# Ordering of the Pool-initialised constants against the Vector engine's sort setup in the four-layer GNN kernel

A Trainium2 kernel in raw Bass, reviewed for correctness before it was run.

## The reference

~~~python
import numpy as np
import jax
import jax.numpy as jnp
def _softmax(x, axis=-1):
    return jax.nn.softmax(x, axis=axis)
def _gelu(x):
    return jax.nn.gelu(x, approximate=True)
def _silu(x):
    return jax.nn.silu(x)
def _sigmoid(x):
    return jax.nn.sigmoid(x)
def _layernorm(x, axis=-1, eps=1e-05):
    m = jnp.mean(x, axis=axis, keepdims=True)
    v = jnp.var(x, axis=axis, keepdims=True)
    return (x - m) / jnp.sqrt(v + eps)
def _scatter_add(tgt, idx, src, axis=0):
    return tgt.at[idx].add(src)
def _segment_sum(src, seg, n):
    return jax.ops.segment_sum(src, seg, n)
kernel_name = 'mk_gnn_preln_d4_gnn_r8_d6eeb2'
def setup_inputs(seed: int=0):
    np.random.seed(seed)
    _w = jnp.asarray
    def _rec_inputs():
        import jax
        import jax.numpy as jnp
        _gk = jax.random.key(seed)
        x = -8.776e-05 + 1 * jax.random.normal(jax.random.fold_in(_gk, 1), (1250, 512), jnp.float32)
        _s = jax.random.randint(jax.random.fold_in(_gk, 2), (10000,), 0, 1250, jnp.int32)
        _d = jax.random.randint(jax.random.fold_in(_gk, 3), (10000,), 0, 1250, jnp.int32)
        _loop = jnp.arange(1250, dtype=jnp.int32)
        src = jnp.concatenate([_s, _d, _loop])
        dst = jnp.concatenate([_d, _s, _loop])
        _o = jnp.argsort(dst, stable=True)
        src = src[_o]
        dst = dst[_o]
        edge_attr_128 = 0.000283511 + 1.00007 * jax.random.normal(jax.random.fold_in(_gk, 13), (21250, 128), jnp.float32)
        edge_weight = jax.random.uniform(jax.random.fold_in(_gk, 15), (21250,), jnp.float32, 0.0, 0.999998)
        edge_weight1 = jax.random.uniform(jax.random.fold_in(_gk, 16), (21250, 1), jnp.float32, 0.0, 0.999994)
        return (x, src, dst, edge_attr_128, edge_weight, edge_weight1)
    x, src, dst, edge_attr_128, edge_weight, edge_weight1 = _rec_inputs()
    def _L0_gnn_setup():
        import jax, jax.numpy as jnp
        import numpy as np
        N_NODES = 1250
        N_EDGES = 20000
        IN_DIM = 512
        OUT_DIM = 512
        LN_EPS = 1e-05
        key = jax.random.key(seed)
        k_x, k_src, k_ws, k_wn = jax.random.split(key, 4)
        x = jax.random.normal(k_x, (N_NODES, IN_DIM), dtype=jnp.float32)
        edge_src = jax.random.randint(k_src, (N_EDGES,), 0, N_NODES, dtype=jnp.int32)
        edge_dst = jnp.repeat(jnp.arange(N_NODES, dtype=jnp.int32), N_EDGES // N_NODES)
        deg = jnp.full((N_NODES,), float(N_EDGES // N_NODES), dtype=jnp.float32)
        scale = 1.0 / np.sqrt(IN_DIM)
        W_self = jax.random.normal(k_ws, (OUT_DIM, IN_DIM), dtype=jnp.float32) * scale
        W_neigh = jax.random.normal(k_wn, (OUT_DIM, IN_DIM), dtype=jnp.float32) * scale
        bias = jnp.zeros((OUT_DIM,), dtype=jnp.float32)
        gamma = jnp.ones((OUT_DIM,), dtype=jnp.float32)
        beta = jnp.zeros((OUT_DIM,), dtype=jnp.float32)
        return {'x': x, 'edge_src': edge_src, 'edge_dst': edge_dst, 'deg': deg, 'W_self': W_self, 'W_neigh': W_neigh, 'bias': bias, 'gamma': gamma, 'beta': beta}
    _L0_gnn_all = _L0_gnn_setup()
    _L0_gnn_in = {k: v for k, v in _L0_gnn_all.items() if k in ('W_self', 'W_neigh', 'bias', 'gamma', 'beta')}
    del _L0_gnn_all
    def _L1_gnn_setup():
        import jax, jax.numpy as jnp
        import numpy as np
        EPS = 1e-12
        def _gcn_conv(x, W, b, src, dst, w, n_nodes):
            h = x @ W
            deg = jax.ops.segment_sum(w, dst, num_segments=n_nodes)
            dinv = jnp.where(deg > 0, jax.lax.rsqrt(deg), 0.0)
            norm = dinv[src] * w * dinv[dst]
            out = jax.ops.segment_sum(h[src] * norm[:, None], dst, num_segments=n_nodes)
            return out + b
        key = jax.random.key(seed)
        ks = jax.random.split(key, 6)
        N, E, F_in, F_hid, F_out = (6250, 50000, 512, 256, 512)
        node_features = jax.random.normal(ks[0], (N, F_in), dtype=jnp.float32)
        node_features = node_features / jnp.linalg.norm(node_features, axis=-1, keepdims=True)
        edge_index = jax.random.randint(ks[1], (2, E), 0, N, dtype=jnp.int64)
        edge_weight = jax.random.uniform(ks[2], (E,), dtype=jnp.float32)
        W1 = jax.random.normal(ks[3], (F_in, F_hid), dtype=jnp.float32) / np.sqrt(F_in)
        b1 = jnp.zeros((F_hid,), dtype=jnp.float32)
        W2 = jax.random.normal(ks[4], (F_hid, F_out), dtype=jnp.float32) / np.sqrt(F_hid)
        b2 = jnp.zeros((F_out,), dtype=jnp.float32)
        return {'node_features': node_features, 'edge_index': edge_index, 'edge_weight': edge_weight, 'W1': W1, 'b1': b1, 'W2': W2, 'b2': b2}
    _L1_gnn_all = _L1_gnn_setup()
    _L1_gnn_in = {k: v for k, v in _L1_gnn_all.items() if k in ('W1', 'b1', 'W2', 'b2')}
    del _L1_gnn_all
    def _L2_gnn_setup():
        import jax, jax.numpy as jnp
        import numpy as np
        N, E = (1250, 18750)
        HD, ED = (512, 128)
        BN_EPS = 1e-05
        key = jax.random.key(seed)
        ks = jax.random.split(key, 16)
        s = 0.02
        return {'h': jax.random.normal(ks[0], (N, HD), jnp.float32), 'edge_index': jax.random.randint(ks[1], (2, E), 0, N, jnp.int32), 'edge_attr': jax.random.normal(ks[2], (E, ED), jnp.float32), 'W1': jax.random.normal(ks[3], (HD, HD + ED), jnp.float32) * s, 'b1': jnp.zeros((HD,), jnp.float32), 'W2': jax.random.normal(ks[4], (HD, HD), jnp.float32) * s, 'b2': jnp.zeros((HD,), jnp.float32), 'W_ih': jax.random.normal(ks[5], (3 * HD, HD), jnp.float32) * s, 'W_hh': jax.random.normal(ks[6], (3 * HD, HD), jnp.float32) * s, 'b_ih': jnp.zeros((3 * HD,), jnp.float32), 'b_hh': jnp.zeros((3 * HD,), jnp.float32), 'gamma': jnp.ones((HD,), jnp.float32), 'beta': jnp.zeros((HD,), jnp.float32), 'run_mean': jnp.zeros((HD,), jnp.float32), 'run_var': jnp.ones((HD,), jnp.float32)}
    _L2_gnn_all = _L2_gnn_setup()
    _L2_gnn_in = {k: v for k, v in _L2_gnn_all.items() if k in ('W1', 'b1', 'W2', 'b2', 'W_ih', 'W_hh', 'b_ih', 'b_hh', 'gamma', 'beta', 'run_mean', 'run_var')}
    del _L2_gnn_all
    def _L3_gnn_setup():
        import jax, jax.numpy as jnp
        import numpy as np
        N_NODES = 6250
        N_EDGES = 20000
        D_IN = 512
        D_OUT = 512
        key = jax.random.key(seed)
        k1, k2, k3, k4, k5, k6 = jax.random.split(key, 6)
        feature = jax.random.normal(k1, (N_NODES, D_IN), dtype=jnp.float32)
        edge_w = jax.random.uniform(k2, (N_EDGES, 1), dtype=jnp.float32)
        W = jax.random.normal(k3, (D_OUT, D_IN), dtype=jnp.float32) / np.sqrt(D_IN)
        b = jax.random.normal(k4, (D_OUT,), dtype=jnp.float32) * 0.01
        src = jax.random.randint(k5, (N_EDGES,), 0, N_NODES, dtype=jnp.int32)
        dst = jax.random.randint(k6, (N_EDGES,), 0, N_NODES, dtype=jnp.int32)
        return {'feature': feature, 'edge_w': edge_w, 'W': W, 'b': b, 'src': src, 'dst': dst}
    _L3_gnn_all = _L3_gnn_setup()
    _L3_gnn_in = {k: v for k, v in _L3_gnn_all.items() if k in ('W', 'b')}
    del _L3_gnn_all
    return {'x': x, 'src': src, 'dst': dst, 'edge_attr_128': edge_attr_128, 'edge_weight': edge_weight, 'edge_weight1': edge_weight1, 'L0_gnn_W_self': _L0_gnn_in['W_self'], 'L0_gnn_W_neigh': _L0_gnn_in['W_neigh'], 'L0_gnn_bias': _L0_gnn_in['bias'], 'L0_gnn_gamma': _L0_gnn_in['gamma'], 'L0_gnn_beta': _L0_gnn_in['beta'], 'L1_gnn_W1': _L1_gnn_in['W1'], 'L1_gnn_b1': _L1_gnn_in['b1'], 'L1_gnn_W2': _L1_gnn_in['W2'], 'L1_gnn_b2': _L1_gnn_in['b2'], 'L2_gnn_W1': _L2_gnn_in['W1'], 'L2_gnn_b1': _L2_gnn_in['b1'], 'L2_gnn_W2': _L2_gnn_in['W2'], 'L2_gnn_b2': _L2_gnn_in['b2'], 'L2_gnn_W_ih': _L2_gnn_in['W_ih'], 'L2_gnn_W_hh': _L2_gnn_in['W_hh'], 'L2_gnn_b_ih': _L2_gnn_in['b_ih'], 'L2_gnn_b_hh': _L2_gnn_in['b_hh'], 'L2_gnn_gamma': _L2_gnn_in['gamma'], 'L2_gnn_beta': _L2_gnn_in['beta'], 'L2_gnn_run_mean': _L2_gnn_in['run_mean'], 'L2_gnn_run_var': _L2_gnn_in['run_var'], 'L3_gnn_W': _L3_gnn_in['W'], 'L3_gnn_b': _L3_gnn_in['b']}
def reference(x, src, dst, edge_attr_128, edge_weight, edge_weight1, L0_gnn_W_self, L0_gnn_W_neigh, L0_gnn_bias, L0_gnn_gamma, L0_gnn_beta, L1_gnn_W1, L1_gnn_b1, L1_gnn_W2, L1_gnn_b2, L2_gnn_W1, L2_gnn_b1, L2_gnn_W2, L2_gnn_b2, L2_gnn_W_ih, L2_gnn_W_hh, L2_gnn_b_ih, L2_gnn_b_hh, L2_gnn_gamma, L2_gnn_beta, L2_gnn_run_mean, L2_gnn_run_var, L3_gnn_W, L3_gnn_b):
    import jax
    import jax.numpy as jnp
    def _L0_gnn_ref(x, edge_src, edge_dst, deg, W_self, W_neigh, bias, gamma, beta):
        import jax, jax.numpy as jnp
        import numpy as np
        N_NODES = 1250
        N_EDGES = 20000
        IN_DIM = 512
        OUT_DIM = 512
        LN_EPS = 1e-05
        n = x.shape[0]
        h_self = jnp.einsum('nd,od->no', x, W_self)
        neigh_sum = jax.ops.segment_sum(x[edge_src], edge_dst, num_segments=n)
        neigh_mean = neigh_sum / jnp.maximum(deg, 1.0)[:, None]
        h_neigh = jnp.einsum('nd,od->no', neigh_mean, W_neigh)
        h = h_self + h_neigh + bias
        mu = jnp.mean(h, axis=-1, keepdims=True)
        var = jnp.mean(jnp.square(h - mu), axis=-1, keepdims=True)
        h = (h - mu) * jax.lax.rsqrt(var + LN_EPS)
        return h * gamma + beta
    def _L1_gnn_ref(node_features, edge_index, edge_weight, W1, b1, W2, b2):
        import jax, jax.numpy as jnp
        import numpy as np
        EPS = 1e-12
        def _gcn_conv(x, W, b, src, dst, w, n_nodes):
            h = x @ W
            deg = jax.ops.segment_sum(w, dst, num_segments=n_nodes)
            dinv = jnp.where(deg > 0, jax.lax.rsqrt(deg), 0.0)
            norm = dinv[src] * w * dinv[dst]
            out = jax.ops.segment_sum(h[src] * norm[:, None], dst, num_segments=n_nodes)
            return out + b
        N = node_features.shape[0]
        loop = jnp.arange(N, dtype=edge_index.dtype)
        src = jnp.concatenate([edge_index[0], loop])
        dst = jnp.concatenate([edge_index[1], loop])
        w = jnp.concatenate([edge_weight, jnp.ones((N,), dtype=edge_weight.dtype)])
        x = _gcn_conv(node_features, W1, b1, src, dst, w, N)
        x = jax.nn.relu(x)
        x = _gcn_conv(x, W2, b2, src, dst, w, N)
        nrm = jnp.linalg.norm(x, axis=-1, keepdims=True)
        return x / jnp.maximum(nrm, EPS)
    def _L2_gnn_ref(h, edge_index, edge_attr, W1, b1, W2, b2, W_ih, W_hh, b_ih, b_hh, gamma, beta, run_mean, run_var):
        import jax, jax.numpy as jnp
        import numpy as np
        N, E = (1250, 18750)
        HD, ED = (512, 128)
        BN_EPS = 1e-05
        src, dst = (edge_index[0], edge_index[1])
        m_in = jnp.concatenate([h[src], edge_attr], axis=1)
        m = jax.nn.relu(m_in @ W1.T + b1) @ W2.T + b2
        agg = jax.ops.segment_sum(m, dst, num_segments=h.shape[0])
        gi = agg @ W_ih.T + b_ih
        gh = h @ W_hh.T + b_hh
        i_r, i_z, i_n = jnp.split(gi, 3, axis=1)
        h_r, h_z, h_n = jnp.split(gh, 3, axis=1)
        r = jax.nn.sigmoid(i_r + h_r)
        z = jax.nn.sigmoid(i_z + h_z)
        n = jnp.tanh(i_n + r * h_n)
        h_new = (1.0 - z) * n + z * h
        bn = gamma * (h_new - run_mean) * jax.lax.rsqrt(run_var + BN_EPS) + beta
        return h + bn
    def _L3_gnn_ref(feature, edge_w, W, b, src, dst):
        import jax, jax.numpy as jnp
        import numpy as np
        N_NODES = 6250
        N_EDGES = 20000
        D_IN = 512
        D_OUT = 512
        m = feature[src] * edge_w
        agg = jax.ops.segment_sum(m, dst, num_segments=feature.shape[0])
        return agg @ W.T + b
    edge_index = jnp.stack([src, dst])
    deg = jnp.maximum(jax.ops.segment_sum(jnp.ones(dst.shape, jnp.float32), dst, num_segments=1250), 1.0)
    h = jnp.maximum(_layernorm(x, axis=-1), 0.0)
    x = x + _L0_gnn_ref(h, src, dst, deg, L0_gnn_W_self, L0_gnn_W_neigh, L0_gnn_bias, L0_gnn_gamma, L0_gnn_beta)
    h = jnp.maximum(_layernorm(x, axis=-1), 0.0)
    x = x + _L1_gnn_ref(h, edge_index, edge_weight, L1_gnn_W1, L1_gnn_b1, L1_gnn_W2, L1_gnn_b2)
    h = jnp.maximum(_layernorm(x, axis=-1), 0.0)
    x = x + _L2_gnn_ref(h, edge_index, edge_attr_128, L2_gnn_W1, L2_gnn_b1, L2_gnn_W2, L2_gnn_b2, L2_gnn_W_ih, L2_gnn_W_hh, L2_gnn_b_ih, L2_gnn_b_hh, L2_gnn_gamma, L2_gnn_beta, L2_gnn_run_mean, L2_gnn_run_var)
    h = jnp.maximum(_layernorm(x, axis=-1), 0.0)
    x = x + _L3_gnn_ref(h, edge_weight1, L3_gnn_W, L3_gnn_b, src, dst)
    return x
_drawn_inputs = setup_inputs
def setup_inputs(seed=0):
    import zlib
    import numpy as np
    out = dict(_drawn_inputs(seed))
    spreads = {'L0_gnn_bias': (0.0, 0.1),
     'L0_gnn_gamma': (1.0, 0.2),
     'L0_gnn_beta': (0.0, 0.1),
     'L1_gnn_b1': (0.0, 2.0),
     'L1_gnn_b2': (0.0, 2.0),
     'L2_gnn_b1': (0.0, 0.287),
     'L2_gnn_b2': (0.0, 0.1),
     'L2_gnn_b_ih': (0.0, 0.462),
     'L2_gnn_b_hh': (0.0, 0.746),
     'L2_gnn_gamma': (1.0, 0.2),
     'L2_gnn_beta': (0.0, 0.1),
     'L2_gnn_run_mean': (0.0, 0.1),
     'L2_gnn_run_var': (1.0, 0.562)}
    factors = {'edge_attr_128': 4.786,
     'edge_weight': 64.0,
     'L3_gnn_b': 34.344,
     'L1_gnn_W1': 6.128,
     'L1_gnn_W2': 2.891}
    for name, (base, spread) in spreads.items():
        noise = np.random.default_rng([zlib.crc32(name.encode()), seed]).standard_normal(out[name].shape)
        drawn = base * np.exp(spread * noise) if base else spread * noise
        out[name] = jnp.asarray(drawn.astype(out[name].dtype))
    for name, factor in factors.items():
        out[name] = (out[name] * factor).astype(out[name].dtype)
    return out
~~~

## The kernel before

This version failed with a data race:

~~~text
RaceCondition: Single-core race (core 0)
WRITE(arena) without proper synchronization with prior op WRITE(arena) which is Pool instruction #19, but this WRITE is only synchronized with Pool instructions through #11.
Prior Instruction I-508 :  PL Memset out=[dt.bfloat16@arena_set+27902:[[81920, 128], [1, 101]]] mode=Const constant=0 
Current Instruction I-6571 : DVE TensorCopy wait:S[step]>=17 out=[dt.bfloat16@arena_set+5270782:[[81920, 34], [1, 101]]] in=[dt.int32@arena_set+28490:[[40960, 34], [1, 101]]] 
~~~

Parts that the change does not touch are left out, as marked.

~~~python
from contextlib import ExitStack
import numpy as np
import concourse.bass as bass
from concourse import mybir
F32 = mybir.dt.float32
I32 = mybir.dt.int32
F32R = mybir.dt.float32r
BF16 = mybir.dt.bfloat16
ALU = mybir.AluOpType
ACT = mybir.ActivationFunctionType
AX_X = mybir.AxisListType.X
P = 128
N = 1250
E = 21250
D = 512
DH = 256
DE = 128
NT = -(-N // P)
KT = D // P
LAST = N - (NT - 1) * P
JV = E // P
REST = E - JV * P
COL = 8
J = -(-(JV + 1) // COL) * COL
PAIR = 2 * P
CELLS = NT * NT
CELL_CHUNKS = (E + CELLS * (P - 1)) // P
CELL_CHUNKS += CELL_CHUNKS % 2
DST_PAIRS = -(-((E + NT * (PAIR - 1)) // PAIR) // 4) * 4
DST_CHUNKS = 2 * DST_PAIRS
AW = CELLS * P
SPARE = 2
SPAN = 512 // (CELLS + 1)
SPANS = -(-J // SPAN)
EW = DE + 4
LN_EPS = 1e-5
BN_EPS = 1e-5
GRU_PIECES = 48
GRU_PIECE = 6 * KT * D // GRU_PIECES
GROUP = 8
WIDE = 2 * GROUP
WHOLE = 3
TURN = 8
PACK = 4
FIELD = 7
PLACED = 4 * TURN
AHEAD = TURN - 2
WORDS = -(-CELL_CHUNKS // PACK)
EARLY = CELL_CHUNKS // TURN // COL
# ... lines 50 to 54 left out
def build_gnn(nc, x_in, src_in, dst_in, attr_in, w_in, w1_in, w_self, w_neigh, b0, gamma0, beta0,
              w1_1, b1_1, w2_1, b2_1, w1_2, b1_2, w2_2, b2_2, w_ih, w_hh, b_ih, b_hh,
              gamma2, beta2, mean2, var2, w_3, b_3, out):
    cell_rows = nc.dram_tensor("cell_rows", (P * (CELL_CHUNKS + SPARE), 4), F32, kind="Internal").ap()
    dst_rows = nc.dram_tensor("dst_rows", (P * (DST_CHUNKS + SPARE), EW), F32, kind="Internal").ap()
    p_rows = nc.dram_tensor("p_rows", (NT * P, D), F32, kind="Internal").ap()
# ... lines 61 to 63 left out
    gru_dram = nc.dram_tensor("wt_gru", (P, len(gru_names) * KT * D), F32, kind="Internal").ap()
    wt_dram = {n: nc.dram_tensor("wt_" + n, (P, KT * D), F32, kind="Internal").ap() for n in wt_names if n not in gru_names}
    for n, name in enumerate(gru_names):
        wt_dram[name] = gru_dram[:, n * KT * D:(n + 1) * KT * D]
    c_dram = [nc.dram_tensor(f"c{k}", (P, D), F32, kind="Internal").ap() for k in range(3)]
    z_dram = nc.dram_tensor("z", (P, NT * D), F32, kind="Internal").ap()
    ys_dram = nc.dram_tensor("ys", (P, NT * D), F32, kind="Internal").ap()
    adj3_dram = nc.dram_tensor("adj3", (P, AW), F32, kind="Internal").ap()
    w1e_dram = nc.dram_tensor("wt_w1e", (P, D), F32, kind="Internal").ap()
    with ExitStack() as ctx:
        def sb(name, shape, dt=F32):
            return ctx.enter_context(nc.sbuf_tensor(name, shape, dt))
        def sem(name):
            return ctx.enter_context(nc.semaphore(name))
        def sb_under(name, shape, dt):
            with nc.sbuf_tensor(name, shape, dt) as tensor:
# ... lines 80 to 86 left out
        def sb_behind(words, name, shape, dt):
            with nc.sbuf_tensor(name + "_before", [P, words], F32):
# ... lines 89 to 130 left out
        pb = [ctx.enter_context(nc.psum_tensor(f"pb{n}", [P, 512], F32)) for n in range(8)]
# ... lines 132 to 135 left out
        O_PARTS = [0, 9, 18, 27, SPANS]
        BATCHES = [0, 2, 6, 14, 24, SPANS]
        SUMMED = [0, 2, 6, 10, 14, 19, 24, 29, SPANS]
        HALF = P // 2
# ... lines 140 to 271 left out
        vec_loaded = sem("vec_loaded")
        const_ready = sem("const_ready")
        zero_ready = sem("zero_ready")
        zeroed = sem("zeroed")
# ... lines 276 to 337 left out
        DINV_AFTER = 1
        BN_AFTER = 4
        BEHIND = 3
# ... lines 341 to 353 left out
        A = numbered(act_jobs)
# ... lines 355 to 366 left out
        V = numbered(dve_jobs)
# ... lines 368 to 371 left out
        ROOT = numbered(root_jobs)
        FIRST_ROWS = [5, 6, 7, 8, 0, 1, 2, 3, 4]
# ... lines 374 to 393 left out
        def _(sp):
            def column(dst, src1d, done):
                sp.dma_start(dst[:, 0:JV], src1d[0:JV * P].rearrange("(p j) -> p j", j=JV)).then_inc(done, 16)
                sp.dma_start(dst[0:REST, JV:JV + 1], src1d[JV * P:E].rearrange("(p j) -> p j", j=1)).then_inc(done, 16)
            sp.wait_ge(const_ready, 1)
            column(srci, src_in, ends_loaded)
            column(dsti, dst_in, ends_loaded)
# ... lines 401 to 559 left out
        def _(pool):
# ... lines 561 to 564 left out
            nc.gpsimd.memset(wt_t, 0.0)
            nc.gpsimd.memset(w1t_t, 0.0).then_inc(const_ready, 1)
            nc.gpsimd.iota(iob_f, [[1, J]], base=0, channel_multiplier=0,
                           allow_small_or_imprecise_dtypes=True)
            nc.gpsimd.iota(pidx, [[P, 3]], base=0, channel_multiplier=1,
                           allow_small_or_imprecise_dtypes=True).then_inc(iota_ready, 1)
            nc.gpsimd.memset(ident[:], 1.0).then_inc(const_ready, 1)
            nc.gpsimd.memset(tri, 1.0).then_inc(const_ready, 1)
            pool.wait_ge(const_ready, 3)
            nc.gpsimd.affine_select(out=ident[:], in_=ident[:], compare_op=ALU.is_equal, fill=0.0, base=0,
                                    pattern=[[1, P]], channel_multiplier=-1).then_inc(const_ready, 1)
            nc.gpsimd.affine_select(out=tri, in_=tri, compare_op=ALU.is_gt, fill=0.0, base=0,
                                    pattern=[[1, P]], channel_multiplier=-1).then_inc(const_ready, 1)
            nc.gpsimd.iota(iota1[:], [[1, P]], base=1, channel_multiplier=0,
                           allow_small_or_imprecise_dtypes=True).then_inc(const_ready, 1)
            nc.gpsimd.memset(onesq, 1.0)
            nc.gpsimd.memset(own, 0.0)
            nc.gpsimd.memset(base_b, 0.0)
            nc.gpsimd.memset(cell_b[:, J:], 0.0)
            nc.gpsimd.memset(oh1[:, J:].rearrange("p j b -> p (j b)"), 0.0).then_inc(const_ready, 1)
            nc.gpsimd.memset(ones[:], 1.0).then_inc(const_ready, 1)
            pool.wait_ge(cells_zeroed, 16)
            passed()
# ... lines 588 to 913 left out
        def _(pe):
# ... lines 915 to 968 left out
            for q in range(len(O_PARTS) - 1):
                pe.wait_ge(hot1_ready, q + 1)
                for g in range(O_PARTS[q], O_PARTS[q + 1]):
                    count_span(g)
            pe.wait_ge(const_ready, 8)
            pe.wait_ge(base_ready, 1)
            for n in range(len(blocks)):
# ... lines 976 to 1101 left out
            def linear_parts(job, left_high, left_low, right_high, right_low):
                b = to_dve(job)
                for k in range(KT):
                    nc.tensor.matmul(b[:], left_high[:, k], right_high[:, k], start=k == 0, stop=False)
                    nc.tensor.matmul(b[:], left_high[:, k], right_low[:, k], start=False, stop=False)
                    ins = nc.tensor.matmul(b[:], left_low[:, k], right_high[:, k], start=False, stop=k == KT - 1)
                ins.then_inc(for_dve, 1)
            for t in range(NT):
                if 2 <= t + 1 < NT:
                    pe.wait_ge(h_ready, NT + t + 2)
                    turn_tile(("h2T", t + 1), h[:, t + 1])
                pe.wait_ge(p_low, KT + t + 1)
                linear_parts(("p2", t), h2T_high[:, t % 2], h2T_low[:, t % 2], w1h_high, w1h_low)
            pe.wait_ge(w1e_loaded, 16)
            pe.wait_ge(dve_read, V[("p2", NT - 1)] + 1)
            def t_edges(i, k):
                c = WIDE * i + k
                pe.wait_ge(erow_landed[k // 4], 16 * i + 16)
                at_least(pe, turned_read, c - 1)
                nc.tensor.transpose(pb[k % 2][:, 0:P], edge_rows(k)[:, 0, 0:DE], ident[:]).then_inc(turned, 1)
            def m_edges(i, k):
                c = WIDE * i + k
                pe.wait_ge(turned_read, c + 1)
                at_least(pe, msg_added, c - 3)
                nc.tensor.matmul(e_bank(k)[:], erowT[:, k % 4], w1e_sb, start=True, stop=True).then_inc(edge_mm, 1)
            def s_edges(i, k):
                c = WIDE * i + k
                whole = k % 4 == WHOLE
                if whole:
                    pe.wait_ge(high_ready, c + 1)
                else:
                    pe.wait_ge(msg_ready, lows(WIDE) * i + lows(k + 1))
                pe.wait_ge(hot_ready, c + 1)
                if k % 2 == 0:
                    at_least(pe, sums_added, WIDE // 2 * i + k // 2 - 1)
                sums, hot = pb[4 + (k // 2) % 2][:], hot_dst[:, k % 4]
                if whole:
                    nc.tensor.matmul(sums, hot.bitcast(F32), rows[:, k % GROUP], start=False, stop=True).then_inc(summed, 1)
                else:
                    nc.tensor.matmul(sums, hot, high[:, k % 4], start=k % 2 == 0, stop=False)
                    nc.tensor.matmul(sums, hot, low_part[:, k % 4], start=False, stop=k % 2 == 1).then_inc(summed, 1)
            for k in range(4):
                t_edges(0, k)
            for k in range(3):
                m_edges(0, k)
            def turn(i, n, first, last):
                for k in range(n):
                    if not last or k + 4 < n:
                        t_edges(i + (k + 4) // WIDE, (k + 4) % WIDE)
                    if not last or k + 3 < n:
                        m_edges(i + (k + 3) // WIDE, (k + 3) % WIDE)
                    if not (first and k == 0):
                        s_edges(i if k else i - 1, (k - 1) % WIDE)
            turns = DST_CHUNKS // WIDE
            turn(0, WIDE, True, False)
            with pe.Fori(1, turns) as i:
                turn(i, WIDE, False, False)
            turn(turns, DST_CHUNKS % WIDE, False, True)
            s_edges(turns, DST_CHUNKS % WIDE - 1)
            pe.wait_ge(sums_added, DST_PAIRS)
            def blocks4(tile):
                return tile.rearrange("p (k n) -> p k n", k=KT)
            def turn_part(kind, t, tile):
                if t >= 2:
                    pe.wait_ge(part_low, 2 * (t - 2) + (1 if kind == "hgT" else 2))
                b = part_bank(kind, t)
                for q in range(KT):
                    ins = nc.tensor.transpose(b[:, q * P:(q + 1) * P], tile[:, q * P:(q + 1) * P], ident[:])
                ins.then_inc(part_turned, 1)
            def turns2(t):
                turn_part("hgT", t, h[:, t])
                turn_part("r2T", t, r2[:, t])
            hg_parts = blocks4(high[:, 0]), blocks4(high[:, 1])
            at_parts = blocks4(high[:, 2]), blocks4(high[:, 3])
            def three_products(t, job, parts, b, first, last):
                bank = to_dve((job, t)) if first else dve_bank((job, t))
                for k in range(KT):
                    if t == 0:
                        pe.wait_ge(weight_low, KT * b + k + 1)
                    high_w, low_w = gru_high[b][k], gru_low[b][:, k]
                    nc.tensor.matmul(bank[:], parts[0][:, k], high_w, start=first and k == 0, stop=False)
                    nc.tensor.matmul(bank[:], parts[0][:, k], low_w, start=False, stop=False)
                    ins = nc.tensor.matmul(bank[:], parts[1][:, k], high_w, start=False, stop=last and k == KT - 1)
                if last:
                    ins.then_inc(for_dve, 1)
            turns2(0)
            for t in range(NT):
                if t + 1 < NT:
                    turns2(t + 1)
                pe.wait_ge(part_low, 2 * t + 1)
                three_products(t, "r", hg_parts, 0, True, False)
                three_products(t, "z", hg_parts, 1, True, False)
                three_products(t, "hn", hg_parts, 2, True, True)
                pe.wait_ge(part_low, 2 * t + 2)
                three_products(t, "r", at_parts, 3, False, True)
                three_products(t, "z", at_parts, 4, False, True)
                three_products(t, "in", at_parts, 5, True, True)
            def sum_rows3(t, rows_of, first, last):
                b = to_dve(("agg3", t)) if first else dve_bank(("agg3", t))
                pe.wait_ge(low3, PARTS3[("matrix", t)] + 1)
                for k in rows_of:
                    if t == 0:
                        pe.wait_ge(low3, PARTS3[("row", k)] + 1)
                    for left, right in ((0, 0), (0, 1), (1, 0)):
                        ins = nc.tensor.matmul(b[:], a3[:, t % 2, left, k], h3[:, right, k],
                                               start=first and k == rows_of[0] and left + right == 0,
                                               stop=last and k == rows_of[-1] and left == 1)
                if last:
                    ins.then_inc(for_dve, 1)
            def sum_neighbours3(t):
                sum_rows3(t, FIRST_ROWS + [NT - 1], True, True)
            def turn3(t):
                pe.wait_ge(dve_read, V[("agg3", t)] + 1)
                turn_tile(("agg3T", t), tiles[:, 2 + t % 2])
            for t in range(2):
                sum_rows3(t, FIRST_ROWS, True, False)
            for t in range(2):
                sum_rows3(t, [NT - 1], False, True)
            turn3(0)
            for t in range(NT):
                if t + 2 < NT:
                    sum_neighbours3(t + 2)
                if t + 1 < NT:
                    turn3(t + 1)
                if t == 0:
                    pe.wait_ge(w3_low, KT)
                pe.wait_ge(agg_low_ready, t + 1)
                linear_parts(("y3", t), hT_high[:, t % 2], agg_low[:, t % 2], ws_high[:, 1], ws_high[:, 0])
        @block.vector
        def _(dve):
            chain = [0]
            def link(ins):
                chain[0] += 1
                ins.then_inc(step, 1)
                dve.wait_ge(step, chain[0])
            vts, vtt, vstt = nc.vector.tensor_scalar, nc.vector.tensor_tensor, nc.vector.scalar_tensor_tensor
            hz = h.rearrange("p t d -> p (t d)")
            zc = (CELL_CHUNKS + SPARE) * 4
            nc.vector.memset(hz[:, 0:zc], 0.0)
            nc.vector.memset(hz[:, zc:], 0.0).then_inc(zero_ready, 1)
            nc.vector.memset(ones_b, 1.0)
            dve.wait_ge(iota_ready, 1)
            nc.vector.tensor_copy(iob, iob_f[:, 0:104])
            vts(below, iob_f[:, 0:P], pidx[:, 0:1], None, ALU.is_gt)
            vts(later[:, 0:SPANS + P], iob_f[:, 0:SPANS + P], float(SPANS), None, ALU.is_ge)
            link(vts(row_p, pidx[:, 0:1], float(HALF), float(-HALF), ALU.is_ge, ALU.mult))
            vtt(row_p, row_p, pidx[:, 0:1], ALU.add)
            dve.wait_ge(ends_loaded, 16 * 4)
            vts(t_i, srci, 7, None, ALU.arith_shift_right)
            link(vts(t_j, dsti, 7, None, ALU.arith_shift_right))
            nc.vector.tensor_copy(st_f, t_i)
            link(nc.vector.tensor_copy(dt_f, t_j))
            link(vstt(cell_b[:, 0:J], dt_f, float(NT), st_f, ALU.mult, ALU.add))
            dve.sem_inc(sort_const, 1)
            for q in range(len(O_PARTS) - 1):
                c = slice(SPAN * O_PARTS[q], min(SPAN * O_PARTS[q + 1], J))
                n = c.stop - c.start
                vtt(oh1[:, c], iob[:, 0:B1].unsqueeze(1).to_broadcast([P, n, B1]),
                    cell_b[:, c].unsqueeze(2).to_broadcast([P, n, B1]), ALU.is_equal).then_inc(hot1_ready, 1)
            vts(row_of, iob_f[:, 0:SPANS].unsqueeze(2).to_broadcast([P, SPANS, P]), row_p, None, ALU.is_equal)
            nc.vector.tensor_copy(dt_b, dt_f)
            vts(t_i, srci, P - 1, None, ALU.bitwise_and)
            link(vts(t_j, dsti, P - 1, None, ALU.bitwise_and))
            nc.vector.tensor_copy(st_f, t_i)
            link(nc.vector.tensor_copy(dt_f, t_j))
            vts(pay1[:, :, 0], st_f, 1.0, -1.0, ALU.add, ALU.mult)
            link(vts(pay1[:, :, 1], dt_f, 1.0, None, ALU.add))
            def whole(b):
                return b[:, 0:SPAN * B1].rearrange("p (j b) -> p b j", j=SPAN)
            dve.wait_ge(for_dve, V["before"] + 1)
            nc.vector.tensor_reduce(before, whole(dve_bank("before")), AX_X, ALU.add).then_inc(dve_read, 1)
            dve.wait_ge(for_dve, V["total"] + 1)
            nc.vector.tensor_reduce(cnts, whole(dve_bank("total")), AX_X, ALU.add).then_inc(dve_read, 1)
            dve.wait_ge(dve_read, V["total"] + 1)
            link(vts(cnts, cnts, float(P - 1), None, ALU.add))
            link(nc.vector.tensor_copy(cnti, cnts))
            link(vts(cnti, cnti, 7, None, ALU.arith_shift_right))
            link(nc.vector.tensor_copy(nsup, cnti))
            link(nc.vector.tensor_tensor_scan(endp, nsup, nsup, 0.0, ALU.add, ALU.max))
            link(vtt(offs, endp, nsup, ALU.subtract))
            link(nc.vector.memset(offs[:, B1 - 1:B1], float(CELL_CHUNKS)))
            link(vstt(before, offs, float(P), before, ALU.mult, ALU.add))
            link(nc.vector.tensor_copy(base_i, before))
            vts(base_t, base_i, 255, None, ALU.bitwise_and)
            link(vts(base_i, base_i, 65280, None, ALU.bitwise_and))
            nc.vector.tensor_copy(base_b[HALF:HALF + SPANS], base_t[0:SPANS])
            nc.vector.tensor_copy(base_b[0:SPANS], base_i[0:SPANS]).then_inc(base_ready, 1)
            def sum_spans(n):
                first, last = SUMMED[n], SUMMED[n + 1]
                hot5 = oh1[:, SPAN * first:SPAN * last].rearrange("p (g j) b -> p g j b", j=SPAN)
                total, more = sums1[:, first:last], more1[:, 0:last - first]
                vtt(total, hot5[:, :, 0], hot5[:, :, 1], ALU.add)
                link(vtt(more, hot5[:, :, 2], hot5[:, :, 3], ALU.add))
                link(vtt(total, total, hot5[:, :, 4], ALU.add))
                vtt(total, total, more, ALU.add).then_inc(sums1_ready, 1)
            def pick_spans(n):
                first, last = SUMMED[n], SUMMED[n + 1]
                b = dve_bank(("slot", n))
                dve.wait_ge(for_dve, V[("slot", n)] + 1)
                for span in range(first, last):
                    k = min(SPAN, J - SPAN * span)
                    ins = vtt(picked[:, span % 2, 0:k],
                              b[:, (span - first) * B1:(span - first + 1) * B1].unsqueeze(1).to_broadcast([P, k, B1]),
                              oh1[:, SPAN * span:SPAN * span + k], ALU.mult)
                    if span < last - 1:
                        link(ins)
                    else:
                        ins.then_inc(dve_read, 1)
                        dve.wait_ge(dve_read, V[("slot", n)] + 1)
                    link(nc.vector.tensor_reduce(sum_a[:, SPAN * span:SPAN * span + k], picked[:, span % 2, 0:k], AX_X, ALU.add))
            sum_spans(0)
            cell5, own5, same5 = (a.rearrange("p (g j) -> p g j", j=SPAN) for a in (cell_b, own, same))
            dve.wait_ge(const_ready, 7)
            link(vtt(own5[:, :, 1:], cell5[:, :, 1:], cell5[:, :, 0:SPAN - 1], ALU.is_equal))
            for d in range(2, SPAN):
                link(vtt(same5[:, :, d:], cell5[:, :, d:], cell5[:, :, 0:SPAN - d], ALU.is_equal))
                link(vtt(own5[:, :, d:], own5[:, :, d:], same5[:, :, d:], ALU.add))
            for n in range(len(BATCHES) - 1):
                c = slice(SPAN * BATCHES[n], min(SPAN * BATCHES[n + 1], J))
                for m in range(SUMMED.index(BATCHES[n]), SUMMED.index(BATCHES[n + 1])):
                    if 2 <= m < len(SUMMED) - 2:
                        sum_spans(m + 1)
                    pick_spans(m)
                link(vtt(t_i[:, c], sum_a[:, c], own[:, c], ALU.add))
                link(vts(t_j[:, c], t_i[:, c], 7, None, ALU.arith_shift_right))
                link(vts(t_i[:, c], t_i[:, c], P - 1, None, ALU.bitwise_and))
                link(nc.vector.tensor_copy(sum_a[:, c], t_i[:, c]))
                link(nc.vector.tensor_copy(sum_b[:, c], t_j[:, c]))
                link(vstt(sum_a[:, c], sum_a[:, c], float(CELL_CHUNKS + SPARE), sum_b[:, c], ALU.mult, ALU.add))
                nc.vector.tensor_copy(idx1[:, c], sum_a[:, c]).then_inc(order_ready[0], 1)
                if n == 0:
                    sum_spans(1)
                    sum_spans(2)
            for col in range(3):
                link(vts(cmp_t[:, 0:CELLS], endp[:, 0:CELLS], pidx[:, col:col + 1], None, ALU.is_le))
                link(nc.vector.tensor_reduce(tabf[:, col:col + 1], cmp_t[:, 0:CELLS], AX_X, ALU.add))
            link(vts(tabf[:, 0:3], tabf[:, 0:3], float(CELLS - 1), float(P), ALU.min, ALU.mult))
            dve.wait_ge(b2_loaded, 16 * KT)
            nc.vector.tensor_copy(b2_wide, b2_col.unsqueeze(2).to_broadcast([P, KT, P])).then_inc(b2_ready, 1)
            nc.vector.tensor_copy(pay2[:].bitcast(I32)[:, :, 0], srci)
            link(vts(pay2[:, :, 1], dt_f, 1.0, -1.0, ALU.add, ALU.mult))
            def places(buckets, bucket_of, chunks, unit, job, idx, tab_cols, width, ready):
                ohb, csb = oh[:, 0:buckets], cs[:, 0:buckets]
                link(vtt(ohb, iob[:, 0:buckets].unsqueeze(2).to_broadcast([P, buckets, J]),
                         bucket_of.unsqueeze(1).to_broadcast([P, buckets, J]), ALU.is_equal))
                flat_oh = ohb.rearrange("p b j -> p (b j)")
                flat_cs = csb.rearrange("p b j -> p (b j)")
                link(nc.vector.tensor_tensor_scan(flat_cs, flat_oh, flat_oh, 0.0, ALU.add, ALU.max))
                link(nc.vector.tensor_copy(pcum[:, 0:buckets], csb[:, :, J - 1]))
                nc.vector.tensor_copy(ptot[:, 0:1], pcum[:, 0:1])
                vtt(ptot[:, 1:buckets], pcum[:, 1:buckets], pcum[:, 0:buckets - 1],
                    ALU.subtract).then_inc(totals_ready, 1)
                b = dve_bank(job)
                dve.wait_ge(for_dve, V[job] + 1)
                link(vts(cnts[:, 0:buckets], b[:, 128:128 + buckets], float(unit - 1), None, ALU.add))
                link(nc.vector.tensor_copy(cnti[:, 0:buckets], cnts[:, 0:buckets]))
                link(vts(cnti[:, 0:buckets], cnti[:, 0:buckets], unit.bit_length() - 1, None, ALU.arith_shift_right))
                link(nc.vector.tensor_copy(nsup[:, 0:buckets], cnti[:, 0:buckets]))
                link(nc.vector.tensor_tensor_scan(endp[:, 0:buckets], nsup[:, 0:buckets], nsup[:, 0:buckets], 0.0,
                                                  ALU.add, ALU.max))
                link(vtt(offs[:, 0:buckets], endp[:, 0:buckets], nsup[:, 0:buckets], ALU.subtract))
                link(vts(offs[:, 0:buckets], offs[:, 0:buckets], float(unit), None, ALU.mult))
                link(nc.vector.memset(offs[:, buckets - 1:buckets], float(chunks * P)))
                link(vtt(offs[:, 0:buckets], offs[:, 0:buckets], b[:, 0:buckets], ALU.add))
                link(vtt(offs[:, 0:buckets], offs[:, 0:buckets], pcum[:, 0:buckets], ALU.subtract))
                link(vtt(offs[:, 0:buckets], offs[:, 0:buckets], ptot[:, 0:buckets], ALU.add))
                ins = vts(offs[:, 0:buckets], offs[:, 0:buckets], -1.0, None, ALU.add)
                ins.then_inc(dve_read, 1)
                dve.wait_ge(dve_read, V[job] + 1)
                for lo in range(0, J, width):
                    c = slice(lo, lo + width)
                    part = sel[:, 0:buckets * width].rearrange("p (b j) -> p b j", b=buckets)
                    for q in range(buckets):
                        ins = vstt(part[:, q], csb[:, q, c], offs[:, q:q + 1], ohb[:, q, c], ALU.add, ALU.mult)
                    link(ins)
                    link(nc.vector.tensor_reduce(sum_a[:, c], part.rearrange("p b j -> p j b"), AX_X, ALU.add))
                    link(nc.vector.tensor_copy(t_i[:, c], sum_a[:, c]))
                    link(vts(t_j[:, c], t_i[:, c], 7, None, ALU.arith_shift_right))
                    link(vts(t_i[:, c], t_i[:, c], P - 1, None, ALU.bitwise_and))
                    link(nc.vector.tensor_copy(sum_a[:, c], t_i[:, c]))
                    link(nc.vector.tensor_copy(sum_b[:, c], t_j[:, c]))
                    link(vstt(sum_a[:, c], sum_a[:, c], float(chunks + SPARE), sum_b[:, c], ALU.mult, ALU.add))
                    nc.vector.tensor_copy(idx[:, c], sum_a[:, c]).then_inc(ready, 1)
                for n, col in enumerate(tab_cols):
                    link(vts(cmp_t[:, 0:buckets - 1], endp[:, 0:buckets - 1], pidx[:, n:n + 1], None, ALU.is_le))
                    link(nc.vector.tensor_reduce(tabf[:, col:col + 1], cmp_t[:, 0:buckets - 1], AX_X, ALU.add))
            places(B2, dt_b, DST_CHUNKS, PAIR, "prefix2", idx2, [3], J, order_ready[1])
            vts(tabf[:, 3:4], tabf[:, 3:4], float(NT - 1), float(D), ALU.min, ALU.mult).then_inc(sorted_all, 1)
            nc.vector.memset(xs[:, NT - 1], 0.0).then_inc(x_free, 1)
            nc.vector.memset(adj[:, 6 * D:], 0.0)
            def inverse_root(job, ap, square):
                square.then_inc(square_ready, 1)
                dve.wait_ge(root_ready, ROOT[job] + 1)
                link(nc.vector.reciprocal(ap, ap))
            def layernorm(job, dst, src):
                link(nc.vector.bn_stats(stats[:], src))
                link(nc.vector.bn_aggr(one_mv[:], stats[:]))
                inverse_root(job, one_rstd[:], vts(one_rstd[:], one_mv[:, 1:2], LN_EPS, None, ALU.add))
                link(vts(dst, src, one_mv[:, 0:1], one_rstd[:], ALU.subtract, ALU.mult))
            def read(job, emit):
                dve.wait_ge(for_dve, V[job] + 1)
                emit(dve_bank(job)).then_inc(dve_read, 1)
                dve.wait_ge(dve_read, V[job] + 1)
            def norm0(t):
                if t >= 4:
                    dve.wait_ge(he_stored[t % 4], 16 * (t // 4))
                    dve.wait_ge(for_act, A[("hsT", t - 4)] + 1)
                dve.wait_ge(xe_loaded[t], 16)
                layernorm(("he", t), he[:, t % 4], xs[:, t])
                vts(he[:, t % 4], he[:, t % 4], 0.0, None, ALU.max).then_inc(he_ready, 1)
            norm0(0)
            norm0(1)
            b = dve_bank("tables")
            dve.wait_ge(for_dve, V["tables"] + 1)
            four = free[0:1, 0:WORDS * PACK].rearrange("p (w k) -> p w k", k=PACK)
            top = free[0:1, D:D + WORDS]
            top_i = free[0:1, D + WORDS:D + 2 * WORDS].bitcast(I32)
            link(nc.vector.tensor_copy(free[0:1, 0:WORDS * PACK], b[0:1, 0:WORDS * PACK]))
            vts(top, four[:, :, 3], float(1 << 2 * FIELD), None, ALU.mult)
            link(vstt(four[:, :, 1], four[:, :, 2], float(1 << FIELD), four[:, :, 1], ALU.mult, ALU.add))
            link(vstt(four[:, :, 1], four[:, :, 0], 1.0 / (1 << FIELD), four[:, :, 1], ALU.mult, ALU.add))
            nc.vector.tensor_copy(top_i, top)
            link(nc.vector.tensor_copy(cells_at, four[:, :, 1]))
            link(vtt(cells_at, cells_at, top_i, ALU.bitwise_or))
            nc.vector.tensor_copy(dst_at, b[0:1, 3 * P:3 * P + DST_PAIRS]).then_inc(dve_read, 1)
            dve.wait_ge(dve_read, V["tables"] + 1)
            dve.wait_ge(vec_loaded, 48)
            for k in range(2):
                dve.wait_ge(wt_stored[k], 16 * (4 - 2 * k))
            for t in range(NT):
                if t + 2 < NT:
                    norm0(t + 2)
                if t >= 2:
                    dve.wait_ge(ye_stored[t % 2], 16 * (t // 2))
                read(("ys", t), lambda b: vtt(ye[:, t % 2], b[:], vec[:, 0], ALU.add))
                if t == 0:
                    dve.wait_ge(m_stored, 16 * 6)
                    dve.wait_ge(cells_zeroed, 16)
                    dve.wait_ge(zeroed, 16 * 6)
                nc.vector.memset(xs[:, t], 0.0)
                nc.vector.memset(h[:, t], 0.0)
                if t < NT // 2:
                    nc.vector.memset(g[:, t * D:(t + 1) * D], 0.0)
            dve.wait_ge(for_act, A[("hsT", NT - 1)] + 1)
            for k in range(4):
                dve.wait_ge(he_stored[k], 16 * ((NT + 3 - k) // 4))
            for k in range(2):
                dve.wait_ge(ye_stored[k], 16 * (NT // 2))
            link(nc.vector.memset(adj[:, 0:6 * D], 0.0))
            def hot(i, k):
                vtt(ohd(k % TURN, 2)[:, :, 0], counting.unsqueeze(1).to_broadcast([P, 2, P]),
                    cellm[:, bass.ds(PLACED * i + k, 2), 1:2].to_broadcast([P, 2, P]), ALU.is_equal).then_inc(dst_hot, 1)
            def table_values(table, last):
                _, values = nc.values_load_multi_w_load_instructions(
                    table, engines=[mybir.EngineType.DVE], min_val=0, max_val=last,
                    skip_runtime_bounds_check_because="the table's entries are counts, cut to the last place by a minimum")
                return values
            def add_block(i, k, at):
                n = PLACED * i + k
                dve.wait_ge(block_done, n + 1)
                at_least(dve, block_added, n)
                cell = matrices[:, :, bass.ds(at, P)]
                vtt(cell, pb[k % 4][:, 0:3 * P].rearrange("p (m d) -> p m d", m=3), cell, ALU.add).then_inc(block_added, 1)
            at_regs = [nc.vector.alloc_register(f"block_at{n}") for n in range(2)]
            def cell_place(word, k):
                reg, field = at_regs[k % 2], k % PACK
                if field == 0:
                    nc.vector.reg_alu(reg, word, P - 1, ALU.bitwise_and)
                    nc.vector.reg_alu(reg, reg, FIELD, ALU.logical_shift_left)
                else:
                    nc.vector.reg_alu(reg, word, (field - 1) * FIELD, ALU.logical_shift_right)
                    nc.vector.reg_alu(reg, reg, (P - 1) << FIELD, ALU.bitwise_and)
                return nc.vector.snap(reg, min_val=0, max_val=(CELLS - 1) * P)
            def turn(i, chunks=PLACED):
                words = table_values(cells_at[0:1, bass.ds(PLACED // PACK * i, -(-chunks // PACK))], (1 << 4 * FIELD) - 1)
                for k in range(chunks):
                    add_block(i, k, cell_place(words[k // PACK], k))
                    if k % 2 == 0 and (chunks == PLACED or k + AHEAD < chunks):
                        hot(i, k + AHEAD)
            counting = pb[4][:, 0:P]
            link(nc.vector.tensor_copy(counting, iota1[:]))
            dve.wait_ge(cells_loaded, 16)
            dve.wait_ge(wt_stored[0], 32)
            turns = CELL_CHUNKS // PLACED
            assert CELL_CHUNKS % PLACED >= TURN
            for k in range(0, AHEAD, 2):
                hot(0, k)
            turn(0)
            with dve.Fori(1, turns) as i:
                turn(i)
            turn(turns, CELL_CHUNKS % PLACED)
            dve.wait_ge(block_added, CELL_CHUNKS)
            def degree(m, group):
                for s in range(1, NT):
                    for n, part in enumerate(group):
                        blocks_of = adj3[:, m, part.start * NT:part.stop * NT].rearrange("p (t s) d -> p t s d", s=NT)
                        total = deg_parts[:, m, part]
                        if s > 1:
# ... lines 1500 to 1719 left out
_INS = ["x", "src", "dst", "edge_attr_128", "edge_weight", "edge_weight1", "L0_gnn_W_self", "L0_gnn_W_neigh",
# ... lines 1721 to 1723 left out
def kernel(**inputs):
# ... lines 1725 to 1730 left out
    for name in _INS:
        a = _np.ascontiguousarray(inputs[name])
        arrays[f"in_{name}_dram"] = a
        args.append(nc.dram_tensor(f"in_{name}_dram", a.shape, _mybir.dt.from_np(a.dtype), kind="ExternalInput").ap())
    args.append(nc.dram_tensor("out_0_dram", (N, D), _mybir.dt.float32, kind="ExternalOutput").ap())
# ... lines 1736 to 1739 left out
~~~

## The change

The Vector engine fills the per-span base table `base_b` on top of a zero background written by Pool, then computes the same-cell ranks in `own`, which also starts from a Pool memset. The change makes the Vector engine wait for the Pool constants before its first write to `base_b`. Because that wait stays ahead of the `own` and `cell_b` uses in the same instruction stream, the later copy of it is dropped.

~~~diff
--- before.py
+++ after.py
@@ -1283,8 +1283,9 @@
             link(vstt(before, offs, float(P), before, ALU.mult, ALU.add))
             link(nc.vector.tensor_copy(base_i, before))
             vts(base_t, base_i, 255, None, ALU.bitwise_and)
             link(vts(base_i, base_i, 65280, None, ALU.bitwise_and))
+            dve.wait_ge(const_ready, 7)
             nc.vector.tensor_copy(base_b[HALF:HALF + SPANS], base_t[0:SPANS])
             nc.vector.tensor_copy(base_b[0:SPANS], base_i[0:SPANS]).then_inc(base_ready, 1)
             def sum_spans(n):
                 first, last = SUMMED[n], SUMMED[n + 1]
@@ -1310,9 +1311,8 @@
                         dve.wait_ge(dve_read, V[("slot", n)] + 1)
                     link(nc.vector.tensor_reduce(sum_a[:, SPAN * span:SPAN * span + k], picked[:, span % 2, 0:k], AX_X, ALU.add))
             sum_spans(0)
             cell5, own5, same5 = (a.rearrange("p (g j) -> p g j", j=SPAN) for a in (cell_b, own, same))
-            dve.wait_ge(const_ready, 7)
             link(vtt(own5[:, :, 1:], cell5[:, :, 1:], cell5[:, :, 0:SPAN - 1], ALU.is_equal))
             for d in range(2, SPAN):
                 link(vtt(same5[:, :, d:], cell5[:, :, d:], cell5[:, :, 0:SPAN - d], ALU.is_equal))
                 link(vtt(own5[:, :, d:], own5[:, :, d:], same5[:, :, d:], ALU.add))
~~~

## The check

The check is the build for the chip, then a run in the instruction-level simulator with its race detector on. The run must end, and the outputs must be finite and agree with the reference within bounds. The ways it can end:

A. it passes
B. a data race: two accesses to the same memory (SBUF, PSUM or DRAM) that nothing orders, a PSUM bank conflict among them
C. a semaphore race: a wait that different increments can meet, or an increment or clear that is not ordered with a wait and can change what the wait sees
D. deadlock or hang: instructions wait on each other for ever, whether the build finds the cycle, the simulator stops, or the run times out
E. NaN or inf turns up in an output or on the way
F. wrong values: finite, but they differ from the reference by more than the check allows
G. a read of memory that was never written or still holds another tile's data, or an access out of bounds
H. the build refuses the kernel: no space, an operand or instruction that the hardware rules do not allow, or a check of the builder such as low-precision accumulation
I. the chip stops the program with an error

## The review, before the run

**The reported pair.** The prior write is a bf16 memset of 128 x 101. The current one is a Vector copy of 34 x 101. NT = 10, CELLS = 100, SPAN = 512 // 101 = 5, J = 168 and SPANS = 34, so this is `memset(base_b, 0.0)` against the copy into `base_b[HALF:HALF + SPANS]`. The addresses agree: 27902 + 64 * 81920 = 5270782.

**Does a count of 7 cover the memset?** Counting back from Pool #19 = `base_b`:
- `own` is #18, `onesq` #17, `iota1` #16, the two selects #15 and #14, `tri` #13 and `ident` #12.
- `pidx` is #11, which matches "through #11" from `iota_ready`.
- `cell_b[:, J:]` is #20, the `oh1` tail #21 and `ones` #22.

The `const_ready` increments are `w1t_t` 1, `ident` 2, `tri` 3, the selects 4 and 5, `iota1` 6, the `oh1` tail 7 and `ones` 8. The seventh is on #21, after #19. The detector orders by position within an engine ("through #11"), so the wait covers #17 to #21. Both copies into `base_b` follow it.

**Semaphore identity.** All eight visible increments come from Pool in program order, and `pe.wait_ge(const_ready, 8)` agrees with that total. No increment from another engine can satisfy 7 early, unless a hidden line adds one.

**Deadlock.** Pool reaches the seventh increment after only `pool.wait_ge(const_ready, 3)`, which its own first three increments meet. Anything hidden at lines 561 to 564 precedes increment 1. SP needs increment 1 before loading `srci` and `dsti`, and the Vector engine has already waited on `ends_loaded`. Nothing before the seventh increment needs `base_ready` or `sums1_ready`, so waiting earlier closes no cycle.

**Removing the later wait.** The same engine has passed the same threshold earlier, so nothing is lost. `own5[:, :, 1:]` is written after #18, `cell5` reads the tail after #20, and the last `sum_spans` reads `oh1` columns up to 170 after #21. `sum_spans(0)` reads only columns 0 to 9, which the Vector engine wrote.

**Reader of `base_b`.** PE waits for `const_ready` 8 and `base_ready` 1. The latter is on the second copy, after the first on the same in-order engine. Rows 34 to 63 and 98 to 127 stay zero from Pool, so no unwritten row enters the contraction.

**Same-engine hazards.** `base_t` is read after the linked `base_i` instruction, which follows it in order. The overwrite of `base_i` after its read is the adjacent write-after-read form that already ran. Reusing `more1` in back-to-back `sum_spans` calls is the same form. In `pick_spans`, either `link` or the `dve_read` wait separates the product from its reduction.

**Numerics.** CELL_CHUNKS is 266, so the largest base is about 34048 plus a small count, below 65536. The split into `& 255` and `& 65280` gives 8-bit significands, exact in bf16. `row_p` folds rows 64 and up onto 0 and up, so `row_of` adds both halves. PSUM blocks hold at most 5 * 101 = 505 columns.

**Earlier consumers.** The counting matmuls finish before `V["total"]`, so the earlier run had already passed them.

**Least trust.** Everything that runs after the old stopping point is unproven by that run: the slot matmuls in the hidden part of the PE block, and later buffers laid over the same arena by `sb_under` and `sb_behind`. A second missing order could sit there. The visible waits show none, and the change only strengthens ordering.

Chances: A 0.79, B 0.09, C 0.01, D 0.02, E 0.01, F 0.05, G 0.02, H 0.005, I 0.005.

Forecast: A

## The result

The version failed with a data race.

~~~text
RaceCondition: Single-core race (core 0)
WRITE(arena) without proper synchronization with prior op READ(arena) which is DVE instruction #66, but this WRITE is only synchronized with DVE instructions through #65.
Prior Instruction I-6621 : DVE TensorTensor wait:S[step]>=37 out=[dt.bfloat16@arena_set+17372:[[81920, 128], [1, 404]]] in=[dt.bfloat16@arena_set+17372:[[81920, 128], [1, 404]], dt.bfloat16@arena_set+20604:[[81920, 128], [1, 404]]] op=AluOpType.add  update:S[sums1_ready]++1
Current Instruction I-6623 : DVE TensorTensor out=[dt.bfloat16@arena_set+20604:[[81920, 128], [1, 404]]] in=[dt.bfloat16@arena_set+3232:[[81920, 128], [505, 4], [1, 101]], dt.bfloat16@arena_set+3333:[[81920, 128], [505, 4], [1, 101]]] op=AluOpType.add  update:S[step]++1
~~~

## The repair

A later version passed the same check. Against the failing version:

~~~diff
--- before.py
+++ after.py
@@ -1286,18 +1286,20 @@
             link(vts(base_i, base_i, 65280, None, ALU.bitwise_and))
             dve.wait_ge(const_ready, 7)
             nc.vector.tensor_copy(base_b[HALF:HALF + SPANS], base_t[0:SPANS])
             nc.vector.tensor_copy(base_b[0:SPANS], base_i[0:SPANS]).then_inc(base_ready, 1)
             def sum_spans(n):
                 first, last = SUMMED[n], SUMMED[n + 1]
                 hot5 = oh1[:, SPAN * first:SPAN * last].rearrange("p (g j) b -> p g j b", j=SPAN)
                 total, more = sums1[:, first:last], more1[:, 0:last - first]
                 vtt(total, hot5[:, :, 0], hot5[:, :, 1], ALU.add)
+                if n:
+                    dve.wait_ge(sums1_ready, n)
                 link(vtt(more, hot5[:, :, 2], hot5[:, :, 3], ALU.add))
                 link(vtt(total, total, hot5[:, :, 4], ALU.add))
                 vtt(total, total, more, ALU.add).then_inc(sums1_ready, 1)
             def pick_spans(n):
                 first, last = SUMMED[n], SUMMED[n + 1]
                 b = dve_bank(("slot", n))
                 dve.wait_ge(for_dve, V[("slot", n)] + 1)
                 for span in range(first, last):
                     k = min(SPAN, J - SPAN * span)
~~~

## Why

The fault is the scratch buffer `more1`, shared by every call of `sum_spans`. Two calls follow each other directly:

`sum_spans(1)`
`sum_spans(2)`

The last instruction of a call is `vtt(total, total, more, ALU.add).then_inc(sums1_ready, 1)`. It reads `more1` and increments `sums1_ready`. It is not wrapped in `link`, so no Vector-engine wait follows it before the next instruction issues. The next call issues `vtt(total, hot5[:, :, 0], hot5[:, :, 1], ALU.add)`, which is also unlinked, and then `link(vtt(more, hot5[:, :, 2], hot5[:, :, 3], ALU.add))`, which overwrites `more1`. `link` puts its wait after the instruction it wraps, so it does not order that write against anything before it.

The addresses fit exactly these two calls. `SUMMED` starts 0, 2, 6, 10, so calls 1 and 2 cover four spans each, 4 * 101 = 404 elements. Take `oh1` from arena element 0. It holds 34 * 505 = 17170 elements, followed by `sums1` at 17170 and `more1` at 17170 + 34 * 101 = 20604.
- The prior instruction writes 17372 = 17170 + 2 * 101, which is `total` for the call starting at span 2, and reads 20604.
- The current instruction writes 20604 and reads 3232 = 6 * 505 + 2 * 101 and 3333, which are `hot5[:, :, 2]` and `hot5[:, :, 3]` for the call starting at span 6.

The last wait the Vector engine made is `S[step]>=37`, carried by the prior instruction. It covers #65, the linked add of `hot5[:, :, 4]`. The read is #66, and nothing between it and I-6623 waits for it. That is the message word for word: "only synchronized with DVE instructions through #65".

In the code printed this is the only such pair of calls. Between calls 0 and 1, and before calls 3 to 7, `pick_spans` and its linked instructions intervene, and a wait on a later Vector instruction covers the earlier add.

The fault was already in the version before the change. That run stopped earlier, at I-6571, the copy into `base_b`. The moved `dve.wait_ge(const_ready, 7)` did cure that first race, since the run now goes past it.

The repair adds two lines after the first add of `sum_spans`: `if n:` and `dve.wait_ge(sums1_ready, n)`. In the code printed, only `sum_spans` increments `sums1_ready`, once per call, in the order 0 to 7. A count of n therefore means that the closing adds of calls 0 to n-1 have completed. For n = 2 the wait covers #66 before `more1` is overwritten. This orders the two accesses; it does not merely quiet the checker. It cannot deadlock, because every increment it needs comes earlier on the same engine. Placing it after the first add is harmless, because that add writes a different slice of `sums1`. For the other n the wait is redundant. The repair contains nothing else.

One point stays open. `vts(base_t, base_i, 255, None, ALU.bitwise_and)` followed at once by the in-place `vts(base_i, base_i, 65280, ...)` is also an unwaited write-after-read on this engine, and no run reported it. That pair is adjacent and in place, while the failing pair has an instruction between and overwrites with fresh data. Which difference the detector goes by is not settled.

## On a chip

Harm is not shown: the Trainium skill's VectorE page measures stale same-engine reads after writes without a semaphore, but gives no measurement of a write overtaking an earlier instruction's read. The skill's TensorE page calls the Vector engine's queue strict FIFO, and the overwrite comes two instructions after the read, so harm looks unlikely, though neither this nor the opposite was run on a chip.

## The review in hindsight

The review came to the exact spot and dismissed it: "Reusing `more1` in back-to-back `sum_spans` calls is the same form." It took the unreported `base_i` pair as proof that the detector also accepts the reuse of `more1`.

The two are not the same form. The `base_i` pair is adjacent and in place. For `more1` the read is the last add of one call, another add lies between, and the writer does not read the buffer. One accepted pair was stretched to cover a different one.

The code showed the gap. The closing add signals only `sums1_ready`, no Vector-side wait on it is printed, and `link` waits after its instruction. Nearly every other reuse of scratch in this region is preceded by a link or by a `dve_read` wait.

The review was right that the moved wait closes the `base_b` race and that code past the old stopping point was unproven. It then aimed that doubt at hidden parts instead of at `sum_spans(1)` and `sum_spans(2)`, which are printed.

## What to carry to other kernels

When a change clears one race, the run reaches code that the old failure hid, so check each reuse of scratch past the old stopping point as if it were new. For a helper called twice in a row, ask which semaphore the second call's first write to shared scratch waits on, and whether that count covers the last read of the first call. A signal for another engine does not by itself order anything on the issuing engine; look for a wait on that engine that covers it, directly or through a later event. One unreported pair does not show that the race detector accepts every write-after-read in an in-order queue.
